# A change to a kernel

A Trainium2 kernel in raw Bass. Each change is traced through the code before it is run; then its result is given, and at the end why.

## The inputs

From the reference program:

~~~python
kernel_name = 'mk_seq_postln_d1_jaxref_r8_bbc902'
_drawn_inputs = setup_inputs
def setup_inputs(seed: int=0):
    np.random.seed(seed)
    _w = jnp.asarray
    def _L0_attn_setup():
        import jax, jax.numpy as jnp
        import numpy as np
        B, N, D = (4, 256, 128)
        H, HD = (16, 64)
        MAX_SEQ = 512
        INNER = H * HD
        def _rope_tables(n, head_dim):
            inv_freq = 1.0 / 10000.0 ** (jnp.arange(0, head_dim, 2, dtype=jnp.float32) / head_dim)
            pos = jnp.arange(n, dtype=jnp.float32)
            ang = pos[:, None] * inv_freq[None, :]
            return (jnp.sin(ang), jnp.cos(ang))
        key = jax.random.key(seed)
        ks = jax.random.split(key, 5)
        s = 0.02
        return {'x': jax.random.normal(ks[0], (B, N, D), dtype=jnp.float32), 'ln_gamma': jnp.ones((D,), jnp.float32), 'ln_beta': jnp.zeros((D,), jnp.float32), 'w_qkv': jax.random.normal(ks[1], (D, 3 * INNER), dtype=jnp.float32) * s, 'w_out': jax.random.normal(ks[2], (INNER, D), dtype=jnp.float32) * s, 'b_out': jnp.zeros((D,), jnp.float32)}
    _L0_attn_in = _L0_attn_setup()
    def _L0_ffn_setup():
        import jax, jax.numpy as jnp
        import numpy as np
        TOPK = 4
        key = jax.random.key(seed)
        ks = jax.random.split(key, 9)
        B, T, D = (4, 256, 128)
        E, H = (32, 128)
        HS = H * TOPK
        s = lambda k, shape, fan: jax.random.normal(k, shape, dtype=jnp.float32) / np.sqrt(fan)
        return {'x': jax.random.normal(ks[0], (B, T, D), dtype=jnp.float32), 'router_w': s(ks[1], (E, D), D), 'router_bias': jnp.zeros((E,), dtype=jnp.float32), 'gate_w': s(ks[2], (E, H, D), D), 'up_w': s(ks[3], (E, H, D), D), 'down_w': s(ks[4], (E, D, H), H), 'sgate_w': s(ks[5], (HS, D), D), 'sup_w': s(ks[6], (HS, D), D), 'sdown_w': s(ks[7], (D, HS), HS)}
    _L0_ffn_in = _L0_ffn_setup()
    _d = {'L0_attn_x': _L0_attn_in['x'], 'L0_attn_ln_gamma': _L0_attn_in['ln_gamma'], 'L0_attn_ln_beta': _L0_attn_in['ln_beta'], 'L0_attn_w_qkv': _L0_attn_in['w_qkv'], 'L0_attn_w_out': _L0_attn_in['w_out'], 'L0_attn_b_out': _L0_attn_in['b_out'], 'L0_ffn_router_w': _L0_ffn_in['router_w'], 'L0_ffn_router_bias': _L0_ffn_in['router_bias'], 'L0_ffn_gate_w': _L0_ffn_in['gate_w'], 'L0_ffn_up_w': _L0_ffn_in['up_w'], 'L0_ffn_down_w': _L0_ffn_in['down_w'], 'L0_ffn_sgate_w': _L0_ffn_in['sgate_w'], 'L0_ffn_sup_w': _L0_ffn_in['sup_w'], 'L0_ffn_sdown_w': _L0_ffn_in['sdown_w']}
    _x0 = _d['L0_attn_x']
    _d['L0_attn_x'] = jax.random.normal(jax.random.fold_in(jax.random.key(seed), 1), (4, 512, 128), dtype=_x0.dtype)
    del _x0
    return _d
def setup_inputs(seed=0):
    import zlib
    import numpy as np
    out = dict(_drawn_inputs(seed))
    spreads = {'L0_attn_ln_gamma': (1.0, 0.2),
     'L0_attn_ln_beta': (0.0, 0.1),
     'L0_attn_b_out': (0.0, 0.1),
     'L0_ffn_router_bias': (0.0, 0.1)}
    factors = {}
    for name, (base, spread) in spreads.items():
        noise = np.random.default_rng([zlib.crc32(name.encode()), seed]).standard_normal(out[name].shape)
        drawn = base * np.exp(spread * noise) if base else spread * noise
        out[name] = jnp.asarray(drawn.astype(out[name].dtype))
    for name, factor in factors.items():
        out[name] = (out[name] * factor).astype(out[name].dtype)
    return out
~~~

## The kernel

This version passes the check below.

~~~python
from contextlib import ExitStack
import numpy as np
import concourse.bass as bass
from concourse import mybir
F32 = mybir.dt.float32
F32R = mybir.dt.float32r
ALU = mybir.AluOpType
ACT = mybir.ActivationFunctionType
AX_X = mybir.AxisListType.X
P = 128
BATCH, SEQ, D = 4, 512, 128
HEADS, HEAD_DIM = 16, 64
TILES = SEQ // P
PAIRS = HEADS // 2
HEAD_SLOTS = BATCH * HEADS
EXPERTS, HIDDEN, TOP_K = 32, 128, 4
SHARED = 4
BLOCKS = EXPERTS + SHARED
ITEMS = BLOCKS * BATCH
EPS = 1e-5
HALF = HEAD_DIM // 2
def positive(eng, sem, value):
    if not isinstance(value, int) or value > 0:
        eng.wait_ge(sem, value)
def at_most(value, limit):
    return min(value, limit) if isinstance(value, int) else value
def run_slots(eng, slot, total, early, late):
    turns = total // 8
    for n in range(-early, 8):
        slot(n // 8, n % 8, lambda k, n=n: 0 <= n + k < total)
    with eng.Fori(1, turns - 1) as h:
        for r in range(8):
            slot(h, r, lambda k: True)
    for n in range(total - 8, total + late):
        slot(n // 8, n % 8, lambda k, n=n: 0 <= n + k < total)
def layer_program(nc, x, gamma, beta, wqkv, wout, bout, rope, router_w, router_b, ffn_w, out):
    with ExitStack() as ctx:
        def sb(name, shape, dt=F32):
            return ctx.enter_context(nc.sbuf_tensor(name, shape, dt))
        def sem(name):
            return ctx.enter_context(nc.semaphore(name))
        psum = ctx.enter_context(nc.psum_tensor("psum", [P, 8, 512], F32))
        ident = sb("ident", [P, P])
        gamma_c = sb("gamma_c", [P, 1])
        beta_c = sb("beta_c", [P, 1])
        eps_c = sb("eps_c", [P, 1])
        ones_c = sb("ones_c", [P, 1])
        bout_row = sb("bout_row", [P, D])
        rbias_row = sb("rbias_row", [P, EXPERTS])
        router_sb = sb("router_sb", [D, EXPERTS])
        rope_sb = sb("rope_sb", [P, 2, 2, SEQ])
        x_tok = sb("x_tok", [P, BATCH * TILES, D])
        normed_tok = sb("normed_tok", [P, BATCH * TILES, D])
        stats = sb("stats", [P, BATCH * TILES, 6])
        mean_var = sb("mean_var", [P, BATCH * TILES, 2])
        std = sb("std", [P, BATCH * TILES, 1])
        xT = sb("xT", [P, BATCH, SEQ])
        xT_hi = sb("xT_hi", [P, BATCH, SEQ], F32R)
        xT_lo = sb("xT_lo", [P, BATCH, SEQ], F32R)
        wqkv_raw = sb("wqkv_raw", [P, 3, P])
        wqkv_hi = sb("wqkv_hi", [P, 3, P], F32R)
        wqkv_lo = sb("wqkv_lo", [P, 3, P], F32R)
        wout_sb = sb("wout_sb", [P, PAIRS, 2, D])
        qk_flat = sb("qk_flat", [P, 2, SEQ])
        qk_swap = sb("qk_swap", [P, 2, SEQ])
        qk_hi = sb("qk_hi", [P, 2, 2, SEQ], F32R)
        qk_lo = sb("qk_lo", [P, 2, 2, SEQ], F32R)
        stacks = sb("stacks", [P, 2, 2, 3, SEQ], F32R)
        v_flat = sb("v_flat", [P, SEQ])
        v_parts = sb("v_parts", [P, 4, 2, TILES, P], F32R)
        neg_max = sb("neg_max", [P, 4, TILES])
        row_sum = sb("row_sum", [P, 4, TILES])
        inv_sum = sb("inv_sum", [P, 4, TILES])
        probs = sb("probs", [P, 4, TILES, SEQ])
        probsT_hi = sb("probsT_hi", [P, TILES, SEQ], F32R)
        probsT_lo = sb("probsT_lo", [P, TILES, SEQ], F32R)
        headT = sb("headT", [P, 2, SEQ])
        logits = sb("logits", [P, 16, EXPERTS])
        row_stat = sb("row_stat", [P, 4, 16])
        SENT = EXPERTS + 4
        scores_r = sb("scores_r", [P, 16, SENT])
        marked = sb("marked", [P, 16, SENT])
        top8 = sb("top8", [P, 16, 8])
        weights_tok = probs[:, 0, :, :].rearrange("p t (a e) -> p (t a) e", e=P)
        weightsT = sb("weightsT", [P, BATCH, SEQ], F32R)
        ffn_raw = sb("ffn_raw", [P, 2, 3, P])
        ffn_hi = sb("ffn_hi", [P, 2, 3, P], F32R)
        ffn_lo = sb("ffn_lo", [P, 2, 3, P], F32R)
        pick = sb("pick", [P, BLOCKS])
        pick_wide = sb("pick_wide", [P, 2, P], F32R)
        yT = probs[:, 3, :, :]
        silu = probs[:, 1, 0:2, :]
        hidden = probs[:, 1, 2:4, :]
        hidden_w = probs[:, 2, 0:2, :]
        hidden_hi = probsT_hi[:, 0:2, :]
        hidden_lo = probsT_lo[:, 0:2, :]
        x_in = [sem(f"x_in{b}") for b in range(BATCH)]
        norm_consts_in = sem("norm_consts_in")
        rope_in = sem("rope_in")
        late_consts_in = sem("late_consts_in")
        ident_step = sem("ident_step")
        eps_set = sem("eps_set")
        back_turned = sem("back_turned")
        summed = sem("summed")
        stats_done = sem("stats_done")
        var_done = sem("var_done")
        std_done = sem("std_done")
        rstd_done = sem("rstd_done")
        normed = sem("normed")
        norm_turned = sem("norm_turned")
        xT_done = sem("xT_done")
        xT_hi_done = sem("xT_hi_done")
        xT_lo_done = sem("xT_lo_done")
        resid_done = sem("resid_done")
        out_done = sem("out_done")
        wqkv_in = sem("wqkv_in")
        wout_in = sem("wout_in")
        wq_staged = [sem(f"wqkv_staged{m}") for m in range(3)]
        wq_step = sem("wq_step")
        q_projected, k_projected, v_projected = sem("q_projected"), sem("k_projected"), sem("v_projected")
        q_flat_done, k_flat_done, v_flat_done = sem("q_flat_done"), sem("k_flat_done"), sem("v_flat_done")
        swapped = [sem("q_swapped"), sem("k_swapped")]
        rope_step = sem("rope_step")
        turned_by = [sem("q_turned_by"), sem("k_turned_by")]
        qk_hi_done = [sem("q_hi_done"), sem("k_hi_done")]
        rotated = [sem("q_rotated"), sem("k_rotated")]
        stacked = [sem("stacked0"), sem("stacked1")]
        v_turned = sem("v_turned")
        v_hi_done, v_lo_done = sem("v_hi_done"), sem("v_lo_done")
        scored = sem("scored")
        maxed = sem("maxed")
        exped = sem("exped")
        inverted = sem("inverted")
        probs_turned = sem("probs_turned")
        probsT_hi_done, probsT_lo_done = sem("probsT_hi_done"), sem("probsT_lo_done")
        mixed = sem("mixed")
        headT_done = sem("headT_done")
        head_projected = sem("head_projected")
        y_added = sem("y_added")
        r_logits = sem("r_logits")
        r_step = sem("r_step")
        r_exp = sem("r_exp")
        r_sent = sem("r_sent")
        weights_done = sem("weights_done")
        weights_turned = sem("weights_turned")
        weightsT_copied = sem("weightsT_copied")
        weightsT_done = sem("weightsT_done")
        pick_step = sem("pick_step")
        ffn_in = [sem("ffn_in0"), sem("ffn_in1")]
        ffn_step = sem("ffn_step")
        ffn_staged = sem("ffn_staged")
        gated, upped, spread = sem("gated"), sem("upped"), sem("spread")
        silu_done = sem("silu_done")
        hidden_done = sem("hidden_done")
        hidden_w_done = sem("hidden_w_done")
        hidden_hi_done, hidden_lo_done = sem("hidden_hi_done"), sem("hidden_lo_done")
        downed = sem("downed")
        ffn_y_out = sem("ffn_y_out")
        x_dram = x.rearrange("b (t p) d -> p b t d", p=P)
        out_dram = out.rearrange("b (t p) d -> p b t d", p=P)
        LATE_CONSTS = 16 * 4
        block = ctx.enter_context(nc.Block())
        def tiles_of(b):
            return slice(TILES * b, TILES * (b + 1))
        @block.sync
        def _(sp):
            sp.dma_start(x_tok[:, tiles_of(0), :], x_dram[:, 0, :, :]).then_inc(x_in[0], 16)
            sp.dma_start(gamma_c[:], gamma).then_inc(norm_consts_in, 16)
            sp.dma_start(beta_c[:], beta).then_inc(norm_consts_in, 16)
            sp.dma_start(wqkv_raw[:], wqkv[:, 0, :, :]).then_inc(wqkv_in, 16)
            sp.dma_start(rope_sb[:], rope).then_inc(rope_in, 16)
            sp.dma_start(bout_row[:], bout).then_inc(late_consts_in, 16)
            sp.dma_start(wout_sb[:], wout).then_inc(wout_in, 16)
            sp.dma_start(rbias_row[:], router_b).then_inc(late_consts_in, 16)
            sp.dma_start(router_sb[:], router_w).then_inc(late_consts_in, 16)
            sp.dma_start(ffn_raw[:], ffn_w[:, 0:2, :, :]).then_inc(late_consts_in, 16)
            def value(v):
                if not isinstance(v, int):
                    sp.compute_val(v)
                return v
            def wait_all(*waits):
                for s, v in [(s, value(v)) for s, v in waits]:
                    positive(sp, s, v)
            def swap(m, done, w):
                wait_all((done, w + 1), (rotated[m], w))
                for piece in range(4):
                    src = HALF * piece
                    dst = HALF * (piece ^ 1)
                    sp.dma_start(qk_swap[dst:dst + HALF, m, :], qk_flat[src:src + HALF, m, :])\
                        .then_inc(swapped[m], 16)
            def stack(w, buf):
                wait_all((rotated[0], w + 1), (rotated[1], w + 1), (scored, 8 * w - 8))
                top, low = slice(0, HEAD_DIM), slice(HEAD_DIM, P)
                for s in range(2):
                    rows = slice(HEAD_DIM * s, HEAD_DIM * (s + 1))
                    for dst, src in ((stacks[top, buf, s, 0:2, :], qk_hi[rows, buf, :, :]),
                                     (stacks[low, buf, s, 0:2, :], qk_lo[rows, buf, :, :]),
                                     (stacks[top, buf, s, 2, :], qk_lo[rows, buf, 1, :]),
                                     (stacks[low, buf, s, 2, :], qk_hi[rows, buf, 1, :])):
                        sp.dma_start(dst.bitcast(F32), src.bitcast(F32)).then_inc(stacked[buf], 16)
            def slot(h, r, live):
                if r % 2 == 1 and live(5):
                    swap(0, q_flat_done, 4 * h + (r + 5) // 2)
                if r % 2 == 0 and live(4):
                    swap(1, k_flat_done, 4 * h + (r + 4) // 2)
                if r % 2 == 0 and live(2):
                    w, buf = 4 * h + (r + 2) // 2, (r + 2) // 2 % 2
                    stack(w, buf)
                if r == 0 and live(8):
                    nxt = value(h + 1)
                    for m in range(3):
                        sp.wait_ge(wq_staged[m], nxt)
                    sp.dma_start(wqkv_raw[:], wqkv[:, bass.ds(nxt, 1), :, :].rearrange("p a m n -> p (a m) n"))\
                        .then_inc(wqkv_in, 16)
            run_slots(sp, slot, HEAD_SLOTS, 5, 4)
            for par in range(2):
                sp.wait_ge(ffn_staged, par + 1)
                sp.dma_start(ffn_raw[:, par, :, :], ffn_w[:, 2 + par, :, :]).then_inc(ffn_in[par], 16)
            with sp.Fori(1, BLOCKS // 2 - 1) as h:
                for par in range(2):
                    block_no, count = value(2 * h + (2 + par)), value(2 * h + (par + 1))
                    sp.wait_ge(ffn_staged, count)
                    sp.dma_start(ffn_raw[:, par, :, :],
                                 ffn_w[:, bass.ds(block_no, 1), :, :].rearrange("p a m n -> p (a m) n"))\
                        .then_inc(ffn_in[par], 16)
            for b in range(BATCH):
                sp.wait_ge(normed, 2 * BATCH + b + 1)
                sp.dma_start(out_dram[:, b, :, :], normed_tok[:, tiles_of(b), :]).then_inc(out_done, 16)
            sp.wait_ge(out_done, 16 * BATCH)
        @block.tensor
        def _(pe):
            def three(dst, w_hi, w_lo, m_hi, m_lo, start=True, stop=True):
                nc.tensor.matmul(dst, w_lo, m_hi, start=start, stop=False)
                nc.tensor.matmul(dst, w_hi, m_lo, start=False, stop=False)
                return nc.tensor.matmul(dst, w_hi, m_hi, start=False, stop=stop)
            def turn_normed(norm, b):
                pe.wait_ge(normed, BATCH * norm + b + 1)
                for i in range(TILES):
                    mm = nc.tensor.transpose(psum[:, b, i * P:(i + 1) * P], normed_tok[:, TILES * b + i, :], ident[:])
                mm.then_inc(norm_turned, 1)
            def turn_back(b):
                for i in range(TILES):
                    mm = nc.tensor.transpose(psum[:, 4 + b, i * P:(i + 1) * P], yT[:, b, i * P:(i + 1) * P], ident[:])
                mm.then_inc(back_turned, 1)
            pe.wait_ge(ident_step, 2)
            def slot(h, r, live):
                t = 8 * h + r
                first = isinstance(t, int) and t + 5 < 2 * BATCH
                if first and t + 5 < BATCH:
                    turn_normed(0, t + 5)
                for q in range(TILES):
                    c = 4 * t + q
                    if live(-2):
                        if q == 0:
                            pe.wait_ge(exped, 4 * (t - 1))
                        positive(pe, probsT_lo_done, c - 8 - 1)
                        for i in range(TILES):
                            mm = nc.tensor.transpose(psum[:, 2 + q % 2, i * P:(i + 1) * P],
                                                     probs[:, (r - 2) % 4, i, q * P:(q + 1) * P], ident[:])
                        mm.then_inc(probs_turned, 1)
                    if live(0):
                        if q == 0 and r % 2 == 0:
                            pe.wait_ge(stacked[r // 2 % 2], 128 * (2 * h + r // 4 + 1))
                        positive(pe, exped, c - 1)
                        st = stacks[:, r // 2 % 2, r % 2]
                        lhs = st[:, 0, q * P:(q + 1) * P]
                        nc.tensor.matmul(psum[:, q % 2, :], lhs, st[:, 2, :], start=True, stop=False)
                        nc.tensor.matmul(psum[:, q % 2, :], lhs, st[:, 1, :], start=False, stop=True)\
                            .then_inc(scored, 1)
                    back = 2 if q >= 2 else 3
                    if live(-back):
                        j, rr = (q + 2) % 4, (r - back) % 8
                        pe.wait_ge(probsT_lo_done, c - 10 + 1)
                        if j == 0:
                            positive(pe, headT_done, t - back - 1)
                            pair = 4 * h + (r - back) // 2
                            pe.wait_ge(v_lo_done, pair + 1)
                        lhs = v_parts[:, rr // 2, rr % 2, j, :]
                        dst = psum[:, 4 + rr % 2, :]
                        nc.tensor.matmul(dst, lhs, probsT_lo[:, j, :], start=(j == 0), stop=False)
                        nc.tensor.matmul(dst, lhs, probsT_hi[:, j, :], start=False, stop=(j == 3))\
                            .then_inc(mixed, 1)
                    if r % 2 == 1 and live(5):
                        b = (r + 5) // 2 % 4
                        w = 4 * h + (r + 5) // 2
                        if q == 1 and first:
                            pe.wait_ge(xT_lo_done, b + 1)
                        if q == 1:
                            positive(pe, v_lo_done, w - 1)
                            positive(pe, k_flat_done, w)
                            pe.wait_ge(wq_staged[0], h + 1 + (r + 5) // 8)
                            three(psum[:, 6, :], wqkv_hi[:, 0, :], wqkv_lo[:, 0, :], xT_hi[:, b, :],
                                  xT_lo[:, b, :]).then_inc(q_projected, 1)
                        if q == 3:
                            pe.wait_ge(q_flat_done, w + 1)
                            pe.wait_ge(wq_staged[1], h + 1 + (r + 5) // 8)
                            three(psum[:, 6, :], wqkv_hi[:, 1, :], wqkv_lo[:, 1, :], xT_hi[:, b, :],
                                  xT_lo[:, b, :]).then_inc(k_projected, 1)
                    if r % 2 == 0 and live(2):
                        b = (r + 2) // 2 % 4
                        w = 4 * h + (r + 2) // 2
                        if q == 1:
                            pe.wait_ge(k_flat_done, at_most(w + 2, PAIRS * BATCH))
                            pe.wait_ge(wq_staged[2], h + 1 + (r + 2) // 8)
                            three(psum[:, 6, :], wqkv_hi[:, 2, :], wqkv_lo[:, 2, :], xT_hi[:, b, :],
                                  xT_lo[:, b, :]).then_inc(v_projected, 1)
                        if q == 3:
                            pe.wait_ge(v_flat_done, w + 1)
                            for i in range(TILES):
                                mm = nc.tensor.transpose(psum[:, 6, i * P:(i + 1) * P],
                                                         v_flat[:, i * P:(i + 1) * P], ident[:])
                            mm.then_inc(v_turned, 1)
                    if q == 3 and live(-3):
                        s = (r - 3) % 2
                        if isinstance(t, int) and t == 3:
                            pe.wait_ge(wout_in, 16)
                        pe.wait_ge(headT_done, t - 3 + 1)
                        positive(pe, y_added, t - 3)
                        weights = wout_sb[:, bass.ds(h + (r - 3) // 8, 1), s, :].rearrange("p a d -> p (a d)")
                        for i in range(TILES):
                            mm = nc.tensor.matmul(psum[:, 7, i * P:(i + 1) * P], headT[:, s, i * P:(i + 1) * P],
                                                  weights, start=True, stop=True)
                        mm.then_inc(head_projected, 1)
            run_slots(pe, slot, HEAD_SLOTS, 5, 4)
            for b in range(BATCH):
                turn_normed(1, b)
            pe.wait_ge(y_added, HEAD_SLOTS)
            pe.wait_ge(xT_done, 2 * BATCH)
            pe.wait_ge(late_consts_in, LATE_CONSTS)
            for n in range(BATCH * TILES):
                mm = nc.tensor.matmul(psum[:, 7, n * EXPERTS:(n + 1) * EXPERTS],
                                      xT[:, n // TILES, (n % TILES) * P:(n % TILES + 1) * P], router_sb[:],
                                      start=True, stop=True)
            mm.then_inc(r_logits, 1)
            pe.wait_ge(weights_done, 1)
            pe.wait_ge(r_sent, 2)
            pe.wait_ge(xT_lo_done, 2 * BATCH)
            for b in range(BATCH):
                for i in range(TILES):
                    mm = nc.tensor.transpose(psum[:, b, i * P:(i + 1) * P], weights_tok[:, TILES * b + i, :],
                                             ident[:])
                mm.then_inc(weights_turned, 1)
            def ffn_slot(h, r, live):
                k, par, b = 8 * h + r, r // 4, r % 4
                if live(0):
                    if b == 0:
                        pe.wait_ge(ffn_staged, 2 * h + par + 1)
                    positive(pe, silu_done, k)
                    three(psum[:, 4, :], ffn_hi[:, par, 0, :], ffn_lo[:, par, 0, :], xT_hi[:, b, :],
                          xT_lo[:, b, :]).then_inc(gated, 1)
                    positive(pe, hidden_done, k)
                    three(psum[:, 5, :], ffn_hi[:, par, 1, :], ffn_lo[:, par, 1, :], xT_hi[:, b, :],
                          xT_lo[:, b, :]).then_inc(upped, 1)
                    if isinstance(k, int) and k < BATCH:
                        pe.wait_ge(weightsT_done, BATCH)
                    positive(pe, hidden_w_done, k)
                    nc.tensor.matmul(psum[:, 6, :], pick_wide[:, par, :], weightsT[:, b, :],
                                     start=True, stop=True).then_inc(spread, 1)
                if live(-2):
                    r2 = (r - 2) % 8
                    par2, b2 = r2 // 4, r2 % 4
                    first = isinstance(k, int) and k - 2 < BATCH
                    last = isinstance(k, int) and k - 2 >= ITEMS - BATCH
                    pe.wait_ge(hidden_lo_done, k - 2 + 1)
                    three(psum[:, b2, :], ffn_hi[:, par2, 2, :], ffn_lo[:, par2, 2, :], hidden_hi[:, r2 % 2, :],
                          hidden_lo[:, r2 % 2, :], start=first, stop=last).then_inc(downed, 1)
            run_slots(pe, ffn_slot, ITEMS, 0, 2)
            pe.wait_ge(hidden_w_done, ITEMS)
            for b in range(BATCH):
                pe.wait_ge(ffn_y_out, b + 1)
                turn_back(b)
        @block.scalar
        def _(act):
            def norm_std(norm, b):
                act.wait_ge(var_done, BATCH * norm + b + 1)
                if norm == 0 and b == 0:
                    act.wait_ge(eps_set, 1)
                nc.scalar.activation(std[:, tiles_of(b), :], mean_var[:, tiles_of(b), 1:2], ACT.Sqrt,
                                     bias=eps_c[:, 0:1]).then_inc(std_done, 1)
            def high_part(norm, b):
                act.wait_ge(xT_done, BATCH * norm + b + 1)
                nc.scalar.activation(xT_hi[:, b, :], xT[:, b, :], ACT.Copy).then_inc(xT_hi_done, 1)
            for b in range(1, BATCH):
                act.dma_start(x_tok[:, tiles_of(b), :], x_dram[:, b, :, :]).then_inc(x_in[b], 16)
            for b in range(BATCH):
                norm_std(0, b)
            high_part(0, 0)
            def slot(h, r, live):
                t = 8 * h + r
                for q in range(TILES):
                    c = 4 * t + q
                    if q == 2 and live(-3):
                        act.wait_ge(mixed, 4 * t - 8)
                        positive(act, head_projected, t - 3 - 1)
                        nc.scalar.activation(headT[:, (r - 3) % 2, :], psum[:, 4 + (r - 3) % 2, :], ACT.Copy)\
                            .then_inc(headT_done, 1)
                    if r % 2 == 1 and q == 2 and live(5):
                        w = 4 * h + (r + 5) // 2
                        act.wait_ge(q_projected, w + 1)
                        positive(act, rotated[0], w)
                        nc.scalar.activation(qk_flat[:, 0, :], psum[:, 6, :], ACT.Copy).then_inc(q_flat_done, 1)
                    if r % 2 == 0 and q == 0 and live(4):
                        w = 4 * h + (r + 4) // 2
                        act.wait_ge(k_projected, w + 1)
                        positive(act, rotated[1], w)
                        nc.scalar.activation(qk_flat[:, 1, :], psum[:, 6, :], ACT.Copy).then_inc(k_flat_done, 1)
                    if r % 2 == 0 and q == 2 and live(2):
                        w = 4 * h + (r + 2) // 2
                        act.wait_ge(v_projected, w + 1)
                        positive(act, v_turned, w)
                        nc.scalar.activation(v_flat[:], psum[:, 6, :], ACT.Copy).then_inc(v_flat_done, 1)
                    for m, when in ((0, r % 2 == 0 and q == 3 and live(4)), (1, r % 2 == 1 and q == 2 and live(3))):
                        if when:
                            w = 4 * h + (r + 4 - m) // 2
                            act.wait_ge(turned_by[m], w + 1)
                            buf = (r + 4 - m) // 2 % 2
                            positive(act, stacked[buf], 128 * (2 * h + (r + 4 - m) // 4))
                            nc.scalar.activation(qk_hi[:, buf, m, :], qk_flat[:, m, :], ACT.Copy)\
                                .then_inc(qk_hi_done[m], 1)
                    if r % 2 == 1 and q == 0 and live(1):
                        w, buf = 4 * h + (r + 1) // 2, (r + 1) // 2 % 4
                        act.wait_ge(v_turned, w + 1)
                        positive(act, mixed, 8 * w - 24)
                        nc.scalar.activation(
                            v_parts[:, buf, :, :, 0:HEAD_DIM].rearrange("p s i d -> p i s d"),
                            psum[:, 6, :].rearrange("p (i s d) -> p i s d", i=TILES, s=2),
                            ACT.Copy).then_inc(v_hi_done, 1)
                    if live(-2):
                        act.wait_ge(probs_turned, c - 8 + 1)
                        positive(act, mixed, c - 8 - 3)
                        nc.scalar.activation(probsT_hi[:, q, :], psum[:, 2 + q % 2, :], ACT.Copy)\
                            .then_inc(probsT_hi_done, 1)
                    if live(0):
                        act.wait_ge(maxed, c + 1)
                        if q == 0:
                            positive(act, probs_turned, 4 * t - 12)
                        nc.scalar.activation(probs[:, r % 4, q, :], psum[:, q % 2, :], ACT.Exp,
                                             bias=neg_max[:, r % 4, q:q + 1],
                                             accum_out=row_sum[:, r % 4, q:q + 1]).then_inc(exped, 1)
                if isinstance(t, int) and 0 < t + 5 < BATCH:
                    high_part(0, t + 5)
            run_slots(act, slot, HEAD_SLOTS, 5, 4)
            for b in range(BATCH):
                norm_std(1, b)
            for b in range(BATCH):
                act.wait_ge(norm_turned, BATCH + b + 1)
                nc.scalar.activation(xT[:, b, :], psum[:, b, :], ACT.Copy).then_inc(xT_done, 1)
            for b in range(BATCH):
                high_part(1, b)
            act.wait_ge(r_step, 3)
            nc.scalar.activation(scores_r[:, :, 0:EXPERTS], logits[:], ACT.Exp).then_inc(r_exp, 1)
            for b in range(BATCH):
                act.wait_ge(weights_turned, b + 1)
                nc.scalar.activation(weightsT[:, b, :], psum[:, b, :], ACT.Copy).then_inc(weightsT_copied, 1)
            def ffn_slot(h, r, live):
                k = 8 * h + r
                if live(0):
                    act.wait_ge(gated, k + 1)
                    positive(act, hidden_done, k - 1)
                    nc.scalar.activation(silu[:, r % 2, :], psum[:, 4, :], ACT.Silu).then_inc(silu_done, 1)
                if live(-1):
                    act.wait_ge(hidden_w_done, k)
                    positive(act, downed, k - 2)
                    nc.scalar.activation(hidden_hi[:, (r - 1) % 2, :], hidden_w[:, (r - 1) % 2, :], ACT.Copy)\
                        .then_inc(hidden_hi_done, 1)
            run_slots(act, ffn_slot, ITEMS, 0, 1)
            for b in range(BATCH):
                act.wait_ge(downed, ITEMS - BATCH + b + 1)
                nc.scalar.activation(yT[:, b, :], psum[:, b, :], ACT.Copy).then_inc(ffn_y_out, 1)
            for b in range(BATCH):
                norm_std(2, b)
        @block.vector
        def _(dve):
            def norm_stats(norm, b):
                for n in range(TILES * b, TILES * (b + 1)):
                    ins = nc.vector.bn_stats(stats[:, n, :], x_tok[:, n, :])
                ins.then_inc(stats_done, 1)
                dve.wait_ge(stats_done, BATCH * norm + b + 1)
                for n in range(TILES * b, TILES * (b + 1)):
                    ins = nc.vector.bn_aggr(mean_var[:, n, :], stats[:, n, :])
                ins.then_inc(var_done, 1)
            def norm_apply(norm, b):
                dve.wait_ge(std_done, BATCH * norm + b + 1)
                nc.vector.reciprocal(std[:, tiles_of(b), :], std[:, tiles_of(b), :]).then_inc(rstd_done, 1)
                dve.wait_ge(rstd_done, BATCH * norm + b + 1)
                for n in range(TILES * b, TILES * (b + 1)):
                    ins = nc.vector.tensor_scalar(normed_tok[:, n, :], x_tok[:, n, :],
                                                  mean_var[:, n, 0:1], std[:, n, :], ALU.subtract, ALU.mult)
                ins.then_inc(normed, 1)
            def add_back(b):
                dve.wait_ge(back_turned, b + 1)
                nc.vector.tensor_tensor(x_tok[:, tiles_of(b), :],
                                        psum[:, 4 + b, :].rearrange("p (i d) -> p i d", i=TILES),
                                        normed_tok[:, tiles_of(b), :], ALU.add).then_inc(summed, 1)
                dve.wait_ge(summed, b + 1)
            nc.vector.memset(eps_c[:], EPS).then_inc(eps_set, 1)
            def first_stats(b):
                dve.wait_ge(x_in[b], 16)
                norm_stats(0, b)
            def scale_turned(b):
                if b == 0:
                    dve.wait_ge(norm_consts_in, 32)
                dve.wait_ge(norm_turned, b + 1)
                nc.vector.tensor_scalar(xT[:, b, :], psum[:, b, :], gamma_c[:, 0:1], beta_c[:, 0:1],
                                        ALU.mult, ALU.add).then_inc(xT_done, 1)
            def low_part(norm, b):
                dve.wait_ge(xT_hi_done, BATCH * norm + b + 1)
                nc.vector.tensor_tensor(xT_lo[:, b, :], xT[:, b, :], xT_hi[:, b, :].bitcast(F32),
                                        ALU.subtract).then_inc(xT_lo_done, 1)
            first_stats(0)
            first_stats(1)
            norm_apply(0, 0)
            first_stats(2)
            first_stats(3)
            scale_turned(0)
            norm_apply(0, 1)
            low_part(0, 0)
            norm_apply(0, 2)
            norm_apply(0, 3)
            for b in range(1, BATCH):
                scale_turned(b)
                low_part(0, b)
            def slot(h, r, live):
                t = 8 * h + r
                for q in range(TILES):
                    c = 4 * t + q
                    if live(0):
                        dve.wait_ge(scored, c + 1)
                        if q == 0:
                            positive(dve, exped, 4 * t - 12)
                        nc.vector.tensor_reduce(neg_max[:, r % 4, q:q + 1], psum[:, q % 2, :], AX_X, ALU.max,
                                                negate=True).then_inc(maxed, 1)
                    if q == 0 and r % 2 == 1 and live(1):
                        w, buf = 4 * h + (r + 1) // 2, (r + 1) // 2 % 4
                        dve.wait_ge(v_hi_done, w + 1)
                        for s in range(2):
                            ins = nc.vector.tensor_tensor(
                                v_parts[:, buf, s, :, HEAD_DIM:P],
                                psum[:, 6, :].rearrange("p (i s d) -> p i s d", i=TILES, s=2)[:, :, s, :],
                                v_parts[:, buf, s, :, 0:HEAD_DIM].bitcast(F32), ALU.subtract)
                        ins.then_inc(v_lo_done, 1)
                    if live(-2):
                        dve.wait_ge(probsT_hi_done, c - 8 + 1)
                        nc.vector.tensor_tensor(probsT_lo[:, q, :], psum[:, 2 + q % 2, :],
                                                probsT_hi[:, q, :].bitcast(F32), ALU.subtract)\
                            .then_inc(probsT_lo_done, 1)
                    if q == 0 and live(-1):
                        dve.wait_ge(exped, 4 * t)
                        positive(dve, y_added, t - 4)
                        nc.vector.reciprocal(inv_sum[:, (r - 1) % 4, :], row_sum[:, (r - 1) % 4, :])\
                            .then_inc(inverted, 1)
                    if q == 1 and live(-4):
                        b = (r - 4) // 2 % 4
                        dve.wait_ge(head_projected, t - 3)
                        positive(dve, y_added, t - 4)
                        if isinstance(t, int) and t == 4:
                            dve.wait_ge(resid_done, 1)
                        for i in range(TILES):
                            n = TILES * b + i
                            ins = nc.vector.scalar_tensor_tensor(
                                x_tok[:, n, :], psum[:, 7, i * P:(i + 1) * P], inv_sum[:, (r - 4) % 4, i:i + 1],
                                x_tok[:, n, :], ALU.mult, ALU.add)
                        ins.then_inc(y_added, 1)
            run_slots(dve, slot, HEAD_SLOTS, 5, 4)
            dve.wait_ge(y_added, HEAD_SLOTS)
            for b in range(BATCH):
                norm_stats(1, b)
            for b in range(BATCH):
                norm_apply(1, b)
            for b in range(BATCH):
                low_part(1, b)
            step = [0]
            def chain(ins):
                step[0] += 1
                ins.then_inc(r_step, 1)
                dve.wait_ge(r_step, step[0])
            def wide(v):
                return v.rearrange("p (n a) -> p n a", a=1).broadcast_to([P, 16, EXPERTS])
            best, total = row_stat[:, 0, :], row_stat[:, 1, :]
            dve.wait_ge(late_consts_in, LATE_CONSTS)
            dve.wait_ge(r_logits, 1)
            chain(nc.vector.tensor_tensor(logits[:], psum[:, 7, :].rearrange("p (n e) -> p n e", e=EXPERTS),
                                          rbias_row[:].rearrange("p (a e) -> p a e", a=1)
                                          .broadcast_to([P, 16, EXPERTS]), ALU.add))
            chain(nc.vector.tensor_reduce(best, logits[:], AX_X, ALU.max))
            chain(nc.vector.tensor_tensor(logits[:], logits[:], wide(best), ALU.subtract))
            dve.wait_ge(r_exp, 1)
            dve.wait_ge(r_sent, 1)
            soft = scores_r[:, :, 0:EXPERTS]
            chain(nc.vector.tensor_reduce(total, soft, AX_X, ALU.add))
            chain(nc.vector.reciprocal(total, total))
            chain(nc.vector.tensor_tensor(soft, soft, wide(total), ALU.mult))
            for n in range(16):
                ins = nc.vector.max(top8[:, n, :], scores_r[:, n, 0:EXPERTS])
            chain(ins)
            chain(nc.vector.memset(top8[:, :, TOP_K:8], -1.0))
            for n in range(16):
                ins = nc.vector.match_replace(marked[:, n, :], top8[:, n, :], scores_r[:, n, :], -2.0)
            chain(ins)
            chosen = weights_tok[:, :, 0:EXPERTS]
            chain(nc.vector.scalar_tensor_tensor(chosen, marked[:, :, 0:EXPERTS], -2.0, soft,
                                                 ALU.is_equal, ALU.mult))
            chain(nc.vector.tensor_reduce(total, chosen, AX_X, ALU.add))
            chain(nc.vector.tensor_scalar(total, total, 1e-12, None, ALU.max))
            chain(nc.vector.reciprocal(total, total))
            chain(nc.vector.tensor_tensor(chosen, chosen, wide(total), ALU.mult))
            nc.vector.tensor_copy(weights_tok[:, :, EXPERTS:2 * EXPERTS], chosen).then_inc(weights_done, 1)
            lo_rows = slice(EXPERTS, 2 * EXPERTS)
            for b in range(BATCH):
                dve.wait_ge(weightsT_copied, b + 1)
                nc.vector.tensor_tensor(weightsT[lo_rows, b, :], psum[lo_rows, b, :],
                                        weightsT[lo_rows, b, :].bitcast(F32), ALU.subtract)\
                    .then_inc(weightsT_done, 1)
            def ffn_slot(h, r, live):
                k = 8 * h + r
                if live(0):
                    dve.wait_ge(silu_done, k + 1)
                    dve.wait_ge(upped, k + 1)
                    nc.vector.tensor_tensor(hidden[:, r % 2, :], psum[:, 5, :], silu[:, r % 2, :], ALU.mult)\
                        .then_inc(hidden_done, 1)
                if live(-1):
                    dve.wait_ge(hidden_hi_done, k)
                    nc.vector.tensor_tensor(hidden_lo[:, (r - 1) % 2, :], hidden_w[:, (r - 1) % 2, :],
                                            hidden_hi[:, (r - 1) % 2, :].bitcast(F32), ALU.subtract)\
                        .then_inc(hidden_lo_done, 1)
                if live(0):
                    dve.wait_ge(spread, k + 1)
                    dve.wait_ge(hidden_done, k + 1)
                    positive(dve, hidden_lo_done, k - 1)
                    nc.vector.tensor_tensor(hidden_w[:, r % 2, :], psum[:, 6, :], hidden[:, r % 2, :], ALU.mult)\
                        .then_inc(hidden_w_done, 1)
            run_slots(dve, ffn_slot, ITEMS, 0, 1)
            for b in range(BATCH):
                add_back(b)
                norm_stats(2, b)
            for b in range(BATCH):
                norm_apply(2, b)
        @block.gpsimd
        def _(pool):
            nc.gpsimd.memset(ident[:], 0.0).then_inc(ident_step, 1)
            pool.wait_ge(ident_step, 1)
            nc.gpsimd.affine_select(out=ident[:], in_=ident[:], compare_op=ALU.not_equal, fill=1.0, base=0,
                                    pattern=[[-1, P]], channel_multiplier=1).then_inc(ident_step, 1)
            picks = [0]
            def pick_chain(ins):
                picks[0] += 1
                ins.then_inc(pick_step, 1)
                pool.wait_ge(pick_step, picks[0])
            pick_chain(nc.gpsimd.memset(pick[:], 0.0))
            for first in (0, EXPERTS):
                pick_chain(nc.gpsimd.affine_select(out=pick[:, 0:EXPERTS], in_=pick[:, 0:EXPERTS],
                                                   compare_op=ALU.not_equal, fill=1.0, base=-first,
                                                   pattern=[[-1, EXPERTS]], channel_multiplier=1))
            pick_chain(nc.gpsimd.affine_select(out=pick[:, EXPERTS:BLOCKS], in_=pick[:, EXPERTS:BLOCKS],
                                               compare_op=ALU.not_equal, fill=1.0, base=-2 * EXPERTS,
                                               pattern=[[0, SHARED]], channel_multiplier=1))
            nc.gpsimd.memset(scores_r[:, :, EXPERTS:SENT], -1.0).then_inc(r_sent, 1)
            pick_chain(nc.gpsimd.memset(ones_c[:], 1.0))
            rope_n, wq_n, ffn_n = [0], [0], [0]
            def split(hi, lo, raw, step, base, beside=None):
                one = ones_c[:, 0:1]
                if len(raw.shape) == 3:
                    one = one.rearrange("p (a b) -> p a b", a=1)
                nc.gpsimd.tensor_tensor(hi, raw, one.broadcast_to(list(raw.shape)), ALU.mult).then_inc(step, 1)
                if beside:
                    beside()
                pool.wait_ge(step, base + 1)
                return nc.gpsimd.tensor_tensor(lo, raw, hi.bitcast(F32), ALU.subtract)
            def stage_qkv(m, n):
                pool.wait_ge(wqkv_in, 16 * n + 16)
                used = (q_projected, k_projected, v_projected)[m]
                positive(pool, used, 4 * n)
                split(wqkv_hi[:, m, :], wqkv_lo[:, m, :], wqkv_raw[:, m, :], wq_step, 3 * n + m)\
                    .then_inc(wq_staged[m], 1)
            def rotate(m, w):
                done = (q_flat_done, k_flat_done)[m]
                pool.wait_ge(done, w + 1)
                pool.wait_ge(swapped[m], 64 * w + 64)
                nc.gpsimd.tensor_tensor(qk_flat[:, m, :], qk_flat[:, m, :], rope_sb[:, m, 0, :], ALU.mult)
                nc.gpsimd.tensor_tensor(qk_swap[:, m, :], qk_swap[:, m, :], rope_sb[:, m, 1, :], ALU.mult)\
                    .then_inc(rope_step, 1)
                pool.wait_ge(rope_step, 2 * w + m + 1)
                nc.gpsimd.tensor_tensor(qk_flat[:, m, :], qk_flat[:, m, :], qk_swap[:, m, :], ALU.add)\
                    .then_inc(turned_by[m], 1)
            def low_parts(m, w, buf):
                pool.wait_ge(qk_hi_done[m], w + 1)
                nc.gpsimd.tensor_tensor(qk_lo[:, buf, m, :], qk_flat[:, m, :], qk_hi[:, buf, m, :].bitcast(F32),
                                        ALU.subtract).then_inc(rotated[m], 1)
            for m in range(3):
                stage_qkv(m, 0)
            pool.wait_ge(rope_in, 16)
            def slot(h, r, live):
                t = 8 * h + r
                if isinstance(t, int) and t == -1:
                    pool.wait_ge(late_consts_in, LATE_CONSTS)
                    pool.wait_ge(normed, BATCH)
                    nc.gpsimd.tensor_tensor(x_tok[:], x_tok[:], bout_row[:].rearrange("p (a d) -> p a d", a=1)
                                            .broadcast_to([P, BATCH * TILES, D]), ALU.add).then_inc(resid_done, 1)
                if r == 2 and live(6):
                    stage_qkv(0, h + 1)
                    stage_qkv(1, h + 1)
                if r % 2 == 0 and live(4):
                    w, buf = 4 * h + (r + 4) // 2, (r + 4) // 2 % 2
                    rotate(0, w)
                    rotate(1, w)
                    low_parts(0, w, buf)
                    low_parts(1, w, buf)
                if r == 5 and live(0) and live(3):
                    stage_qkv(2, h + 1)
            run_slots(pool, slot, HEAD_SLOTS, 5, 4)
            pool.wait_ge(probs_turned, 4 * HEAD_SLOTS)
            nc.gpsimd.memset(weights_tok[:, :, 2 * EXPERTS:P], 0.0).then_inc(pick_step, 1)
            pool.wait_ge(pick_step, picks[0] + 1)
            nc.gpsimd.memset(weights_tok[:, :, 2 * EXPERTS:2 * EXPERTS + 1], 1.0).then_inc(r_sent, 1)
            def stage_block(h, par):
                e = 2 * h + par
                if isinstance(h, int) and h == 0:
                    pool.wait_ge(late_consts_in, LATE_CONSTS)
                else:
                    pool.wait_ge(ffn_in[par], 16 * h)
                positive(pool, downed, 4 * e - 4)
                def widen():
                    nc.gpsimd.tensor_copy(pick_wide[:, par, :], pick[:, bass.ds(e, 1)].broadcast_to([P, P]))
                split(ffn_hi[:, par, :, :], ffn_lo[:, par, :, :], ffn_raw[:, par, :, :], ffn_step, e, widen)\
                    .then_inc(ffn_staged, 1)
            stage_block(0, 0)
            stage_block(0, 1)
            def ffn_slot(h, r, live):
                par = r // 4
                if r % 4 == 0 and live(4) and (not isinstance(h, int) or h > 0 or par == 1):
                    if par == 0:
                        stage_block(h, 1)
                    else:
                        stage_block(h + 1, 0)
            run_slots(pool, ffn_slot, ITEMS, 0, 0)
def rope_tables():
    inv_freq = (np.float32(1.0) / np.float32(10000.0) ** (np.arange(0, HEAD_DIM, 2, dtype=np.float32) / np.float32(HEAD_DIM)))
    ang = np.arange(SEQ, dtype=np.float32)[None, :] * inv_freq.astype(np.float32)[:, None]
    cos, sin = np.cos(ang), np.sin(ang)
    cos = np.concatenate([cos] * 4, 0)
    sin = np.concatenate([-sin, sin] * 2, 0)
    k = np.stack([cos, sin], 1)
    return np.ascontiguousarray(np.stack([k * np.float32(HEAD_DIM ** -0.5), k], 1).astype(np.float32))
def kernel(**inputs):
    import numpy as _np
    import concourse.bacc as _bacc
    from concourse import mybir as _mybir
    from concourse.bass_utils import run_bass_kernel_spmd as _run
    a = {k: _np.asarray(v) for k, v in inputs.items()}
    wqkv = a["L0_attn_w_qkv"].reshape(D, 3, PAIRS, P).transpose(0, 2, 1, 3)
    wo = a["L0_attn_w_out"].reshape(PAIRS, 2, HEAD_DIM, D).transpose(2, 0, 1, 3)
    wo = _np.concatenate([wo, wo], 0)
    gate = _np.concatenate([a["L0_ffn_gate_w"], a["L0_ffn_sgate_w"].reshape(SHARED, HIDDEN, D)], 0).transpose(2, 0, 1)
    up = _np.concatenate([a["L0_ffn_up_w"], a["L0_ffn_sup_w"].reshape(SHARED, HIDDEN, D)], 0).transpose(2, 0, 1)
    down = _np.concatenate([a["L0_ffn_down_w"].transpose(2, 0, 1),
                            a["L0_ffn_sdown_w"].reshape(D, SHARED, HIDDEN).transpose(2, 1, 0)], 1)
    ffn = _np.stack([gate, up, down], 2)
    arrays = {
        "x": a["L0_attn_x"],
        "gamma": a["L0_attn_ln_gamma"].reshape(D, 1),
        "beta": a["L0_attn_ln_beta"].reshape(D, 1),
        "wqkv": wqkv,
        "wout": wo,
        "bout": _np.broadcast_to(a["L0_attn_b_out"], (P, D)),
        "rope": rope_tables(),
        "router_w": a["L0_ffn_router_w"].T,
        "router_b": _np.broadcast_to(a["L0_ffn_router_bias"], (P, EXPERTS)),
        "ffn_w": ffn,
    }
    arrays = {f"in_{k}": _np.ascontiguousarray(v) for k, v in arrays.items()}
    nc = _bacc.Bacc("TRN2", target_bir_lowering=False, num_devices=1)
    args = [nc.dram_tensor(k, v.shape, _mybir.dt.from_np(v.dtype), kind="ExternalInput").ap()
            for k, v in arrays.items()]
    out = nc.dram_tensor("out_0", (BATCH, SEQ, D), _mybir.dt.float32, kind="ExternalOutput").ap()
    layer_program(nc, *args, out)
    r = _run(nc, [arrays], core_ids=[0])
    return r.results[0]["out_0"]
~~~

## The check

Each version is built for the chip and then run in the instruction-level simulator with its race detector on. The run must end, and the outputs must be finite and agree with the reference within bounds. A version can fail by a data race, a semaphore race, a deadlock, NaN or inf, wrong values, a read of memory that it has not written, or a refusal by the build. The simulator fills memory that was never written with NaN and refuses most reads of bytes that still belong to an earlier tile.

## Change 1, to the kernel above

~~~diff
--- before.py
+++ after.py
@@ -160,6 +160,20 @@
         out_dram = out.rearrange("b (t p) d -> p b t d", p=P)
         LATE_CONSTS = 16 * 4
         block = ctx.enter_context(nc.Block())
+        def rotate(eng, m, w):
+            done = (q_flat_done, k_flat_done)[m]
+            eng.wait_ge(done, w + 1)
+            eng.wait_ge(swapped[m], 64 * w + 64)
+            eng.tensor_tensor(qk_flat[:, m, :], qk_flat[:, m, :], rope_sb[:, m, 0, :], ALU.mult)
+            eng.tensor_tensor(qk_swap[:, m, :], qk_swap[:, m, :], rope_sb[:, m, 1, :], ALU.mult)\
+                .then_inc(rope_step, 1)
+            eng.wait_ge(rope_step, 2 * w + m + 1)
+            eng.tensor_tensor(qk_flat[:, m, :], qk_flat[:, m, :], qk_swap[:, m, :], ALU.add)\
+                .then_inc(turned_by[m], 1)
+        def low_parts(eng, m, w, buf):
+            eng.wait_ge(qk_hi_done[m], w + 1)
+            eng.tensor_tensor(qk_lo[:, buf, m, :], qk_flat[:, m, :], qk_hi[:, buf, m, :].bitcast(F32),
+                              ALU.subtract).then_inc(rotated[m], 1)
         def tiles_of(b):
             return slice(TILES * b, TILES * (b + 1))
         @block.sync
@@ -517,11 +531,22 @@
             low_part(0, 0)
             norm_apply(0, 2)
             norm_apply(0, 3)
-            for b in range(1, BATCH):
+            def start_slot(t):
+                b = t + 5
                 scale_turned(b)
+                w = (t + 4) // 2
+                if t % 2 == 0:
+                    rotate(dve, 0, w)
+                    rotate(dve, 1, w)
+                    low_parts(dve, 0, w, w)
                 low_part(0, b)
+                if t % 2 == 0:
+                    low_parts(dve, 1, w, w)
+            dve.wait_ge(rope_in, 16)
             def slot(h, r, live):
                 t = 8 * h + r
+                if isinstance(t, int) and -4 <= t <= -2:
+                    start_slot(t)
                 for q in range(TILES):
                     c = 4 * t + q
                     if live(0):
@@ -672,20 +697,6 @@
                 positive(pool, used, 4 * n)
                 split(wqkv_hi[:, m, :], wqkv_lo[:, m, :], wqkv_raw[:, m, :], wq_step, 3 * n + m)\
                     .then_inc(wq_staged[m], 1)
-            def rotate(m, w):
-                done = (q_flat_done, k_flat_done)[m]
-                pool.wait_ge(done, w + 1)
-                pool.wait_ge(swapped[m], 64 * w + 64)
-                nc.gpsimd.tensor_tensor(qk_flat[:, m, :], qk_flat[:, m, :], rope_sb[:, m, 0, :], ALU.mult)
-                nc.gpsimd.tensor_tensor(qk_swap[:, m, :], qk_swap[:, m, :], rope_sb[:, m, 1, :], ALU.mult)\
-                    .then_inc(rope_step, 1)
-                pool.wait_ge(rope_step, 2 * w + m + 1)
-                nc.gpsimd.tensor_tensor(qk_flat[:, m, :], qk_flat[:, m, :], qk_swap[:, m, :], ALU.add)\
-                    .then_inc(turned_by[m], 1)
-            def low_parts(m, w, buf):
-                pool.wait_ge(qk_hi_done[m], w + 1)
-                nc.gpsimd.tensor_tensor(qk_lo[:, buf, m, :], qk_flat[:, m, :], qk_hi[:, buf, m, :].bitcast(F32),
-                                        ALU.subtract).then_inc(rotated[m], 1)
             for m in range(3):
                 stage_qkv(m, 0)
             pool.wait_ge(rope_in, 16)
@@ -699,12 +710,12 @@
                 if r == 2 and live(6):
                     stage_qkv(0, h + 1)
                     stage_qkv(1, h + 1)
-                if r % 2 == 0 and live(4):
+                if r % 2 == 0 and live(4) and not (isinstance(t, int) and t < 0):
                     w, buf = 4 * h + (r + 4) // 2, (r + 4) // 2 % 2
-                    rotate(0, w)
-                    rotate(1, w)
-                    low_parts(0, w, buf)
-                    low_parts(1, w, buf)
+                    rotate(pool, 0, w)
+                    rotate(pool, 1, w)
+                    low_parts(pool, 0, w, buf)
+                    low_parts(pool, 1, w, buf)
                 if r == 5 and live(0) and live(3):
                     stage_qkv(2, h + 1)
             run_slots(pool, slot, HEAD_SLOTS, 5, 4)
~~~

### Trace

1. Hunks, in order.
- Block head: `rotate(eng, m, w)` and `low_parts(eng, m, w, buf)` become shared. They touch `qk_flat`, `qk_swap`, `qk_hi`, `qk_lo`, `rope_sb` and the semaphores `q_flat_done`, `k_flat_done`, `swapped`, `rope_step`, `turned_by`, `qk_hi_done`, `rotated`.
- Vector: the loop over b = 1..3 of `scale_turned`/`low_part` becomes `start_slot(t)` for t = -4, -3, -2. It adds rotations and low parts for pairs 0 and 1. A `rope_in` wait is added.
- GpSimd: the local definitions go.
- GpSimd slot: the rotation is skipped when `t < 0`, and the calls take `pool`.

2. Indices. `run_slots` runs n from -5 with h = n // 8 and r = n % 8, so `t = 8 * h + r` is n. `start_slot(-4)` has b=1, w=0; -3 has b=2 and no rotation; -2 has b=3, w=1. The old buffer, `(r + 4) // 2 % 2`, gives 0 at t=-4 (r=4) and 1 at t=-2 (r=6), equal to w. GpSimd resumes at t=0 with w=2. Every pair is rotated exactly once.

3. Operands. All are fp32 or float32r SBUF tiles starting at partition 0, legal inputs for VectorE and all in one quadrant, so the hang condition that the Trainium skill's VectorE page gives for inputs in different quadrants does not arise. `rope_sb` is covered by `dve.wait_ge(rope_in, 16)`. The final add reads `qk_flat`, written by the first multiply, and `qk_swap`, written by the second. Only the second increments `rope_step`, but the VectorE queue is strict FIFO and the wait names the later instruction, so the earlier result is covered.

4. Can the two engines' increments of one semaphore mix? VectorE takes `rope_step` to 4. GpSimd for w=2 first needs `q_flat_done` at 3. ScalarE gives that after `positive(act, rotated[0], w)` with w=2. `rotated[0]` reaches 2 in VectorE's `low_parts(dve, 0, 1, 1)`, which is issued after VectorE has waited for `rope_step` 4. The GpSimd increments are therefore behind all four. `turned_by[0]` and `rotated[0]` hand over through the same wait; the m=1 pair hands over through `k_flat_done` 3, behind `rotated[1]` 2. No mixing is found.

5. Progress at t=-5 and t=-4. PE at t=-5 turns batch 0, waits `xT_lo_done` 1 (given by `low_part(0, 0)`), projects q for w=0, waits `q_flat_done` 1, then projects k. ScalarE copies q at t=-5 and k at t=-4 q=0. SP swaps both.
VectorE in `start_slot(-4)`: `scale_turned(1)` needs `norm_turned` 2, from PE at t=-4. `rotate` of m=0 and m=1 needs the two flats and swaps. `low_parts(dve, 0, 0, 0)` needs `qk_hi_done[0]` 1, given by ScalarE at t=-4 q=3 after `turned_by[0]` 1. `low_part(0, 1)` needs `xT_hi_done` 2, from the end of ScalarE's t=-4.
These all advance.

6. Last line of `start_slot(-4)`: `low_parts(dve, 1, 0, 0)` waits for `qk_hi_done[1]` 1. ScalarE gives it at t=-3, q=2, but in that same q it first issues the q copy of w=1, behind `act.wait_ge(q_projected, 2)`. Does PE reach that projection? At t=-3 q=1, w=1: `xT_lo_done` 2 has just been given; `positive(pe, v_lo_done, w - 1)` has value 0 and vanishes; `k_flat_done` 1 holds; `wq_staged[0]` 1 holds. PE projects, `rotated[0]` 1 is present, ScalarE copies q and then makes the high k part. The wait opens.

7. t=-3 on VectorE: `scale_turned(2)` and `low_part(0, 2)` need `norm_turned` 3 and `xT_hi_done` 3, both available. PE then projects k for w=1.

8. t=-2. PE turns batch 3, then at q=1 waits `k_flat_done` at `at_most(0 + 2, 32)` = 2. ScalarE gives it at q=0, with `k_projected` 2 and `rotated[1]` 1 present. PE projects v for w=0, ScalarE copies it, PE transposes it (`v_turned` 1). VectorE does `scale_turned(3)`, both rotations of w=1, `low_parts(dve, 0, 1, 1)` with `qk_hi_done[0]` 2 from ScalarE's t=-2 q=3, and `low_part(0, 3)` with `xT_hi_done` 4. It then reaches `low_parts(dve, 1, 1, 1)`, which waits for `qk_hi_done[1]` 2.

9. Who supplies `qk_hi_done[1]` 2? ScalarE's m=1 branch, `r % 2 == 1 and q == 2 and live(3)`: t=-3 gave 1, t=-1 (r=7) gives 2. At t=-1, ScalarE passes q=0: `v_turned` 1 is there, so `v_hi_done` becomes 1. At q=2 the q copy comes before the m loop: w = -4 + 12 // 2 = 2, `act.wait_ge(q_projected, 3)`.
Who supplies `q_projected` 3? PE at t=-1, q=1, w=2: `positive(pe, v_lo_done, w - 1)` is now a wait for `v_lo_done` 1.
Who supplies `v_lo_done` 1? Only VectorE's slot branch `if q == 0 and r % 2 == 1 and live(1)`. At t=-3, t+1 = -2 is not live; t=-1 is the first. VectorE issues it after `start_slot(-2)` returns.

10. The ring is closed: VectorE at `qk_hi_done[1]` 2 → ScalarE at `q_projected` 3 → PE at `v_lo_done` 1 → VectorE's t=-1. Could an alternate provider break it? `v_lo_done` has one increment site, `q_projected` one, `qk_hi_done` one. The engines wait in program order. In the old code this last low part sat on GpSimd, so VectorE was free to run the t=-1 subtraction. The ring does not depend on timing.

11. Remaining places. `scale_turned` now reads PSUM banks 1 to 3 later. PE's first score into bank 1 and first probability transposes into banks 2 and 3 come at t≥0, far behind `xT_lo_done` of those batches for the banks in question. Buffer ordering through SP's `stack` is unchanged: it waits for `rotated[0]` and `rotated[1]`; `stack(1, ...)` at t=0 would never start. The GpSimd t=-1 residual add still waits for `normed` 4, and x_tok is not touched by `start_slot`.

12. Weighing. The semaphore handover between engines closes through `rotated[m]` and the flat copies. The cycle of step 10 is certain on every schedule and is met before any score is computed; no race or bad value is found ahead of it. The forecast is a deadlock in the prologue, with VectorE stopped in `start_slot(-2)`.

Verdict before the run: it deadlocks (chance of passing: 3 in 100).

### Result

The version deadlocked.

~~~text
DeadlockException: Deadlock detected!
simulate(): machine quiescent with 17 timeline(s) still parked — deadlock:
  core 0 I-2692: parked on SemWait { wait: SyncWait { sync_type: semaphore, id: 128, ant_name: Some("q_projected"), wait_mode: sem_ge_imm, wait_value: Some(3), wait_reg: None }, receive_overhead_ns: 4 }
  core 0 I-4078: parked on SemWait { wait: SyncWait { sync_type: semaphore, id: 140, ant_name: Some("k_hi_done"), wait_mode: sem_ge_imm, wait_value: Some(2), wait_reg: None }, receive_overhead_ns: 7 }
  core 0 I-484: parked on SemWait { wait: SyncWait { sync_type: semaphore, id: 147, ant_name: Some("v_lo_done"), wait_mode: sem_ge_imm, wait_value: Some(1), wait_reg: None }, receive_overhead_ns: 12 }
[cut]
~~~

## Trying a fix

Steps 9 and 10 found it: `q_projected` 3 is ScalarE's park, `k_hi_done` 2 VectorE's, `v_lo_done` 1 TensorE's. The message is cut, 17 timelines parked. Repair: issue pair 1's second low part behind the subtraction at t=-1; pair 0's can stay.

~~~diff
--- before.py
+++ after.py
@@ -541,5 +541,5 @@
                     low_parts(dve, 0, w, w)
                 low_part(0, b)
-                if t % 2 == 0:
+                if t == -4:
                     low_parts(dve, 1, w, w)
             dve.wait_ge(rope_in, 16)
@@ -565,4 +565,6 @@
                                 v_parts[:, buf, s, :, 0:HEAD_DIM].bitcast(F32), ALU.subtract)
                         ins.then_inc(v_lo_done, 1)
+                        if isinstance(t, int) and t == -1:
+                            low_parts(dve, 1, 1, 1)
                     if live(-2):
                         dve.wait_ge(probsT_hi_done, c - 8 + 1)
~~~

VectorE now gives `v_lo_done` 1 before it waits for `qk_hi_done[1]` 2, so TensorE projects q for w=2 and ScalarE makes the high part. `rotated[1]` 2 comes at t=-1; its readers, the k copy, `swap` and `stack(1, ...)`, wait at t=0. GpSimd's later increments still follow through `k_flat_done` 3. The remaining risk is a hidden ordering fault in the two-engine handover; none is found. Chance of passing: 90 in 100.

The patched version passed the check.

The run confirms that the patched version ends without a reported race and agrees with the reference; it was not run on a chip. Correction to "GpSimd's later increments still follow through `k_flat_done` 3": the first two, of `rope_step` and `turned_by[0]` in `rotate(pool, 0, 2)`, follow `q_flat_done` 3. The patch cures the fault. It gives up only issuing that low part before the subtraction.

## Why change 1 failed

The rule comes from the code: each engine executes its waits in program order, so a wait must not stand ahead of an increment on which its supplier depends. No timing enters, so a chip would hang too (not run); the Trainium skill's page on debugging hangs names unsatisfiable semaphore waits as a cause.

The trace in hindsight. The forecast was right, and steps 9 and 10 decided it. The progress in steps 5 to 8 is borne out by where the engines stopped. The patched version supports the handover of `rope_step` and `rotated` in step 4 and the ordered banks in step 11, as far as the simulator checks them; the failing run stopped before GpSimd's share of the handover and before any score.

To carry over. When work moves from one in-order engine to another, take each wait that moves with it, and each wait of the receiving engine that now stands ahead of a moved increment, and follow its supplier through the waits ahead of that supplier, until it is clear that none needs an increment that the receiving engine issues after the wait. Do this for every trip in which the work moves: here trip -4 advanced and trip -2 did not.
